# A change to a kernel

A Trainium2 kernel in Tile for eight cores. Each change is traced through the code before it is run; then its result is given, and at the end why.

## The inputs

From the reference program:

~~~python
kernel_name = 'mk_recurrent_d1_jaxref_r8_94d95e'
~~~

The reference program's inputs, by name, type and shape, before any split over the cores:

~~~text
L0_attn_x: bfloat16 [4, 512, 256]
L0_attn_Wq: bfloat16 [256, 2048]
L0_attn_Wk: bfloat16 [256, 512]
L0_attn_Wv: bfloat16 [256, 512]
L0_attn_Wo: bfloat16 [2048, 256]
L0_ffn_gate_w: bfloat16 [16, 256]
L0_ffn_w_gate_up: bfloat16 [16, 256, 352]
L0_ffn_w_down: bfloat16 [16, 176, 256]
L0_ffn_shared_gate_up: bfloat16 [256, 704]
L0_ffn_shared_down: bfloat16 [352, 256]
~~~

## The kernel

This version passes the check below. Parts that the changes do not touch are left out, as marked.

~~~python
import contextlib
import functools
import math
import numpy as np
import concourse.bass as bass
from concourse import mybir
from concourse.libnrt import (
    PhysicalAddress,
    get_dma_mask_from_physical,
    logical_to_physical_core_id,
)
from concourse.masks import make_identity
BF = mybir.dt.bfloat16
HF = mybir.dt.float16
F32 = mybir.dt.float32
AF = mybir.ActivationFunctionType
OP = mybir.AluOpType
AX = mybir.AxisListType
NH = 8
S = 512
NT = 4
D = 256
CAP = 32
FFN_BIAS = 15.0
# ... lines 25 to 36 left out
def rope_tables():
    inv = 1.0 / (10000.0 ** (np.arange(64, dtype=np.float64) / 64.0))
    pos = np.arange(S, dtype=np.float64)
    fr = np.outer(inv, pos)
    fr = np.concatenate([fr, fr], 0)
    sc = (pos + 32.0) / 64.0
    xs = np.where((np.arange(128) % 2 == 0)[:, None], sc[None, :], 1.0 / sc[None, :])
    sgn = np.where(np.arange(128) < 64, -1.0, 1.0)[:, None]
# ... lines 45 to 51 stand in the diff
def route(arm, rank_to, rank_from=None):
    base = arm.logical - arm.logical % 8
    chip = phys_of(arm.node_id_4)[base : base + 8]
# ... lines 55 to 156 stand in the diff
    x, wq, wk, wv, wo = (ins["L0_attn_" + n] for n in ("x", "Wq", "Wk", "Wv", "Wo"))
    gw, wgu, wdn, sgu, sdn = (
        ins["L0_ffn_" + n]
        for n in ("gate_w", "w_gate_up", "w_down", "shared_gate_up", "shared_down")
    )
    out = outs[0]
    V, A, G, T, Y = nc.vector, nc.scalar, nc.gpsimd, nc.tensor, nc.sync
    tab_d = nc.inline_tensor(rope_tables(), name="rope")
    with (
        tc.sbuf_pool(name="const", bufs=1) as cp,
        tc.sbuf_pool(name="work", bufs=3) as wp,
        tc.psum_pool(name="pmm", bufs=2) as pmm,
        tc.psum_pool(name="pss", bufs=4) as pss,
        tc.psum_pool(name="ptr", bufs=2) as ptr,
        tc.sbuf_pool(name="shared", bufs=1) as sh,
        contextlib.ExitStack() as es,
    ):
        yb = sh.tile([128, NT, D], BF, name="yb")
        yo = sh.tile([128, NT, D], BF, name="yo")
        fin = [sh.tile([128, 8, D], BF, name=f"fin{i}") for i in range(NT)]
        tcc = es.enter_context(
            tc.collective(
                replica_groups=[list(range(8))], shared_outs=[yo[:]] + [f[:] for f in fin], sems=5
# ... lines 180 to 182 left out
        ms.enter_context(tc.manual_schedule(engines={ET.PE, ET.Activation, ET.DVE, ET.Pool, ET.SP}))
        def mm(dt=F32, shape=(128, 512)):
            return pmm.tile(list(shape), dt, name="mm", tag="mm")
        def sp_tile(dt=F32, shape=(128, 512)):
            return pss.tile(list(shape), dt, name="sp", tag="sp")
        def tp_tile(dt=BF, shape=(128, 2, 512)):
            return ptr.tile(list(shape), dt, name="tp", tag="tp")
        def sb(shape, dt, name):
            return cp.tile(list(shape), dt, name=name)
        x_sb = sb([128, NT, D], BF, "x_sb")
        Y.dma_start(out=x_sb[:, 0:2], in_=x[0, 0:256].rearrange("(t p) f -> p t f", p=128))
        A.dma_start(out=x_sb[:, 2:4], in_=x[0, 256:512].rearrange("(t p) f -> p t f", p=128))
        gw_sb = sb([16, D], BF, "gw_sb")
        A.dma_start(out=gw_sb[:], in_=gw[:, :])
        wk_sb = sb([128, 2, 256], BF, "wk_sb")
        Y.dma_start(out=wk_sb[:], in_=wk.rearrange("(c p) f -> p c f", p=128))
        wq_sb = [sb([128, 2, 512], BF, f"wq_sb{g}") for g in range(2)]
# ... lines 200 to 210 stand in the diff
        wsrc = sb([128, 512], BF, "wsrc")
        V.memset(wsrc[:], 0.0)
        ones = sb([128, 128], BF, "ones")
        V.memset(ones[:], 1.0)
        warm = sb([128, 1], F32, "warm")
# ... lines 216 to 239 stand in the diff
        idw = sb([16, 24], BF, "idw")
        V.tensor_copy(idw[:, 0:16], idb[0:16, 0:16])
        V.tensor_copy(idw[:, 16:24], idb[0:16, 0:8])
        perm = sb([16, 16], BF, "perm")
        V.tensor_copy(perm[:], idw[:, bass.ds(hv * 8, 16)])
        def warm_pe(n):
            w = sp_tile()
            for _ in range(n):
                T.matmul(w[:], lhsT=wsrc[:, 0:128], rhs=wsrc[:], start=True, stop=True)
        warm_pe(4)
        xT = sb([128, 2, S], BF, "xT")
        st = sb([128, NT, 6], F32, "st")
        mv = sb([128, NT, 2], F32, "mv")
        rstd = sb([128, NT], F32, "rstd")
# ... lines 254 to 256 left out
        xtp = [mm(BF) for _ in range(2)]
        for half in range(2):
            for c in range(2):
                for t in (2 * half, 2 * half + 1):
                    T.transpose(xtp[c][:, t * 128 : (t + 1) * 128], x_sb[:, t, c * 128 : (c + 1) * 128], idb[:])
        for t in range(NT):
            V.bn_stats(st[:, t], x_sb[:, t])
        for t in range(NT):
            V.bn_aggr(mv[:, t], st[:, t])
        for c in range(2):
# ... lines 267 to 272 stand in the diff
        sgu_sb = sb([128, 2, 2, 176], BF, "sgu_sb")
        sgu_v = sgu.rearrange("(c p) (g f) -> p c g f", p=128, g=2)
        for c in range(2):
            G.dma_start(out=sgu_sb[:, c], in_=sgu_v[:, c, :, bass.ds(h2 * 176, 176)])
        gps = mm(F32, (128, 32))
        for c in range(2):
            T.matmul(
# ... lines 280 to 283 left out
        lg = mm(F32, (128, NT + 1, 16))
        for c in range(2):
            T.matmul(lg[:, NT], lhsT=ones[:], rhs=gwT[:, c], start=c == 0, stop=c == 1)
        for t in range(NT):
            for c in range(2):
# ... lines 289 to 308 stand in the diff
        V.tensor_tensor(
            out=ng[:], in0=gsum[:].unsqueeze(1).broadcast_to([128, NT, 16]),
            in1=mv[:, :, 0:1].broadcast_to([128, NT, 16]), op=OP.mult,
        )
        lgs = sb([128, NT, 16], F32, "lgs")
        V.tensor_tensor(out=lgs[:], in0=lg[:, 0:NT], in1=ng[:], op=OP.subtract)
        qr = sb([128, NH, S], HF, "qr")
# ... lines 316 to 324 stand in the diff
        def ev32(n):
            return {"A": 0.06 + n * 0.000833, "V": 0.07 + n / 960.0}
        def ev16(n):
            return {"V": 0.07 + n / 1920.0, "A": 0.06 + n * 0.000833}
        def copy(eng, dst, src):
            if eng == "A":
                A.copy(dst, src)
            else:
                V.tensor_copy(dst, src)
        tiles = {}
        def proj(key, w, cols):
            def f(eng):
                ps = sp_tile()
                tiles[key] = ps
                for c in range(2):
                    T.matmul(ps[:], lhsT=w[:, c, cols : cols + 128], rhs=xnT[:, c], start=c == 0, stop=c == 1)
            return f
        def swap(w, r, hs):
            Y.dma_start(out=w[0:64, hs], in_=r[64:128, hs])
            Y.dma_start(out=w[64:128, hs], in_=r[0:64, hs])
        KE = []
        for h in range(2):
            k = op(f"K{h}", pe(1024), proj(("k", h), wk_sb, h * 128), alloc=["sp"], bias=60)
# ... lines 348 to 359 stand in the diff
        pm1 = sb([128, 32], BF, "pm1")
        ex = sb([128, NT, 16], F32, "ex")
        Pm = sb([128, CAP, 8, NT], BF, "Pm")
# ... lines 363 to 365 left out
        Pc = sb([128, 8, NT, CAP], BF, "Pc")
        def r1(e):
            for t in range(NT):
                V.max(top[:, t], lgs[:, t])
            V.tensor_tensor(
                out=msk[:].rearrange("p e t -> p t e"), in0=lgs[:, :, 0:8],
                in1=top[:, :, 1:2].broadcast_to([128, NT, 8]), op=OP.is_ge,
            )
        def r2(e):
            V.tensor_tensor(
                out=dl[:], in0=lgs[:], in1=top[:, :, 0:1].broadcast_to([128, NT, 16]), op=OP.subtract
            )
            V.tensor_tensor(
                out=dl[:], in0=dl[:], in1=rstd[:].unsqueeze(2).broadcast_to([128, NT, 16]), op=OP.mult
            )
        def fpos(e):
            tiles["pos"] = mm(F32, (128, 64))
            mv2 = msk[:].rearrange("p e t -> p (e t)")
            T.matmul(tiles["pos"][:, 0:32], lhsT=ltri[:], rhs=mv2, start=True, stop=True)
            T.matmul(tiles["pos"][0:1, 32:64], lhsT=ones[:, 0:1], rhs=mv2, start=True, stop=True)
        def fpm1(e):
            V.scalar_tensor_tensor(
                out=pm1[:], in0=tiles["pos"][:, 0:32], scalar=1.0, in1=msk[:].rearrange("p e t -> p (e t)"),
                op0=OP.add, op1=OP.mult,
            )
        def fpm(e):
            V.tensor_tensor(
                out=Pm[:].rearrange("p s e t -> p s (e t)"), in0=iota1[:],
                in1=pm1[:].unsqueeze(1).broadcast_to([128, CAP, 32]), op=OP.is_equal,
            )
        def r3(e):
            V.tensor_reduce(out=sm[:], in_=ex[:], axis=AX.X, op=OP.add)
            V.reciprocal(rs[:], sm[:])
            V.tensor_tensor(
                out=cw[:].rearrange("p e t -> p t e"), in0=ex[:, :, 0:8],
                in1=rs[:].unsqueeze(2).broadcast_to([128, NT, 8]), op=OP.mult,
            )
        def fpc(e):
            G.tensor_tensor(
                out=Pc[:].rearrange("p e t s -> p (e t) s"), in0=Pm[:].rearrange("p s e t -> p (e t) s"),
                in1=cw[:].rearrange("p e t -> p (e t)").unsqueeze(2).broadcast_to([128, 32, CAP]), op=OP.mult,
# ... lines 407 to 409 left out
        def fld(e):
            regs["cnt"] = nc.values_load(
                cnt[:], engines=[ET.PE, ET.Activation, ET.Pool], min_val=0, max_val=128,
                skip_runtime_bounds_check_because="a count of the tokens of one 128-token tile",
            )
        R1 = op("R1", {"V": 0.75}, r1, bias=50)
        R2 = op("R2", {"V": 0.45}, r2, deps=[R1], bias=40)
        POS = op("POS", {"PE": 0.05}, fpos, deps=[R1], alloc=["mm"], bias=50)
        PM1 = op("PM1", {"V": 0.15}, fpm1, deps=[POS], bias=50)
        PM = op("PM", {"V": 0.61}, fpm, deps=[PM1], bias=50)
        CM = op(
            "CM", {"V": 0.13},
            lambda e: V.tensor_reduce(out=cnt[:], in_=tiles["pos"][0:1, 32:64], axis=AX.X, op=OP.max), deps=[PM1, PM],
            free=["mm"], bias=45,
        )
        LD = op("LD", {"PE": 0.4}, fld, deps=[CM], also={"A": 0.4, "G": 0.4}, bias=45)
        EX = op("EX", {"A": 0.15}, lambda e: A.activation(ex[:], dl[:], AF.Exp), deps=[R2], bias=40)
        R3 = op("R3", {"V": 0.7}, r3, deps=[EX], bias=30)
        PC = op("PC", {"G": 2.3}, fpc, deps=[PM, R3])
        QE = []
        for h in range(NH):
            k = op(f"Q{h}", pe(1024), proj(("q", h), wq_sb[h // 4], (h % 4) * 128), alloc=["sp"], bias=25 - h)
            QE.append(
# ... lines 433 to 445 stand in the diff
                ps = sp_tile(F32, (128, 256))
                tiles["v", t] = ps
                for c in range(2):
                    T.matmul(
                        ps[:], lhsT=xnT[:, c, t * 128 : (t + 1) * 128], rhs=wv_sb[:, c], start=c == 0, stop=c == 1
                    )
            def fve(e, t=t):
                if e == "A":
                    A.mul(v_sb[:, t], tiles["v", t][:], 0.5)
                else:
                    V.tensor_scalar(
                        out=v_sb[:, t], in0=tiles["v", t][:], scalar1=0.5, scalar2=None, op0=OP.mult
# ... lines 458 to 481 stand in the diff
        for eh in range(2):
            for c in range(2):
                def fg(e, eh=eh, c=c):
                    gp = mm()
                    tiles["g", eh, c] = gp
                    gv = gp[:].rearrange("p (e t s) -> p e t s", e=4, t=NT)
                    for t in range(NT):
                        T.matmul(
                            gv[:, :, t], lhsT=xn[:, t, c * 128 : (c + 1) * 128], rhs=Pv[:, eh * 4 : eh * 4 + 4, t],
                            start=True, stop=True,
                        )
                k = op(f"GA{eh}{c}", pe(512), fg, deps=[PM], alloc=["mm"], bias=30)
                GE[eh, c] = op(
                    f"GE{eh}{c}", ev32(512),
                    lambda e, eh=eh, c=c: copy(
                        e, XgT[eh][:, c].rearrange("p e s -> p (e s)"), tiles["g", eh, c][:]
                    ),
                    deps=[k], free=["mm"], bias=30,
                )
        PcT = sb([128, 8, 128], BF, "PcT")
        PCTE = []
        for eh in range(2):
            def fp(e, eh=eh):
                tp = tp_tile(BF, (128, 512))
                tiles["pct", eh] = tp
                for a in range(4):
                    T.transpose(
                        tp[:, a * 128 : (a + 1) * 128], Pc[:, eh * 4 + a].rearrange("p t s -> p (t s)"), idb[:]
                    )
            k = op(f"PCT{eh}", pe(512), fp, deps=[PC], alloc=["tp"])
            PCTE.append(
                op(
                    f"PCTE{eh}", ev16(512),
                    lambda e, eh=eh: copy(
                        e, PcT[:, eh * 4 : eh * 4 + 4].rearrange("p e t -> p (e t)"), tiles["pct", eh][:]
                    ),
# ... lines 518 to 523 stand in the diff
        HM, YE, GU, SIL = [], [], [], []
        for e_ in range(8):
            def fgu(e, e_=e_):
                gp = sp_tile()
                tiles["gu", e_] = gp
                for j in range(4):
                    for c in range(2):
                        T.matmul(
                            gp[0:88, j * 128 : (j + 1) * 128],
                            lhsT=gu_sb[e_ // 4][:, e_ % 4, c, j * 88 : j * 88 + 88],
# ... lines 534 to 540 stand in the diff
            SIL.append(
# ... lines 542 to 548 stand in the diff
                op(
                    f"HM{e_}", {"V": 0.34},
                    lambda e, e_=e_: V.tensor_tensor(
                        out=hTs[:, e_], in0=sgs[:, e_], in1=tiles["gu", e_][0:88, 256:512], op=OP.mult
                    ),
                    deps=[SIL[-1]], free=["sp"], bias=FFN_BIAS,
                )
            )
            if e_ % 2:
                def fdn(e, p=e_ // 2):
                    yp = mm()
                    tiles["yp", p] = yp
                    for a in range(2):
                        for j in range(2):
                            T.matmul(
# ... lines 564 to 570 stand in the diff
                        lambda e, p=e_ // 2: copy(
                            e, Ye[:, 2 * p : 2 * p + 2].rearrange("p e f -> p (e f)"), tiles["yp", p][:]
                        ),
                        deps=[k], free=["mm"], bias=FFN_BIAS,
                    )
                )
        hS = sb([88, 2, S], BF, "hS")
        sS = sb([88, 2, S], BF, "sS")
        HSM, SSIL = [], []
        for j in range(2):
            def fsh(e, j=j):
                gs = [sp_tile() for _ in range(2)]
                tiles["sh", j] = gs
                for g in range(2):
                    for c in range(2):
                        T.matmul(
                            gs[g][0:88], lhsT=sgu_sb[:, c, g, j * 88 : j * 88 + 88], rhs=xnT[:, c],
                            start=c == 0, stop=c == 1,
                        )
            k = op(f"SH{j}", pe(2048), fsh, alloc=["sp", "sp"], after=7.0, bias=FFN_BIAS - 2)
# ... lines 591 to 597 stand in the diff
                op(
                    f"HSM{j}", {"V": 0.61},
                    lambda e, j=j: V.tensor_tensor(
                        out=hS[:, j], in0=sS[:, j], in1=tiles["sh", j][1][0:88], op=OP.mult
                    ),
# ... lines 603 to 608 stand in the diff
            for t in range(NT):
                for j in range(2):
                    T.matmul(
# ... lines 612 to 614 left out
            for a in range(8):
                for t in range(NT):
                    T.matmul(
# ... lines 618 to 624 stand in the diff
                free=[] if t < 2 else ["tp"], bias=FFN_BIAS,
            )
            for t in range(NT)
        ]
        cwo = sb([128, 32], F32, "cwo")
        cg = sb([88, S], F32, "cg")
        cu = sb([88, S], F32, "cu")
        cth = sb([88, S], F32, "cth")
        hx2 = sb([88, 2, S], BF, "hx2")
        yx = sb([128, NT, D], F32, "yx")
        yacc = sb([128, NT, D], F32, "yacc")
        def overflow(pg, pu):
            G.tensor_scalar(out=cwo[:], in0=pm1[:], scalar1=float(-CAP), scalar2=0.0, op0=OP.add, op1=OP.max)
            G.tensor_scalar(out=cwo[:], in0=cwo[:], scalar1=1.0, scalar2=None, op0=OP.min)
            G.tensor_tensor(out=cwo[:], in0=cwo[:], in1=cw[:].rearrange("p e t -> p (e t)"), op=OP.mult)
            G.memset(yacc[:], 0.0)
            for a in range(8):
                for j in range(2):
                    for q, ps in ((j, pg), (j + 2, pu)):
                        for c in range(2):
                            T.matmul(
                                ps[0:88], lhsT=gu_sb[a // 4][:, a % 4, c, q * 88 : q * 88 + 88], rhs=xnT[:, c],
                                start=c == 0, stop=c == 1,
                            )
                    A.activation(cth[:], pg[0:88], AF.Tanh, scale=0.5)
                    A.copy(cg[:], pg[0:88])
                    A.copy(cu[:], pu[0:88])
                    G.tensor_tensor(out=cg[:], in0=cg[:], in1=cu[:], op=OP.mult)
                    G.tensor_scalar(out=cth[:], in0=cth[:], scalar1=1.0, scalar2=0.5, op0=OP.add, op1=OP.mult)
                    G.tensor_tensor(out=hx2[:, j], in0=cth[:], in1=cg[:], op=OP.mult)
                for t in range(NT):
                    ps = pg if t % 2 else pu
                    for j in range(2):
                        T.matmul(
                            ps[:, 0:256], lhsT=hx2[:, j, t * 128 : (t + 1) * 128], rhs=dn_sb[:, a, j],
                            start=j == 0, stop=j == 1,
                        )
                    A.mul(yx[:, t], ps[:, 0:256], cwo[:, a * 4 + t : a * 4 + t + 1])
                G.tensor_tensor(out=yacc[:], in0=yacc[:], in1=yx[:], op=OP.add)
            G.tensor_tensor(out=yb[:], in0=yb[:], in1=yacc[:], op=OP.add)
        def fif(e):
            with tc.If(regs["cnt"] > CAP, preferred_fallthrough_block=False):
                overflow(*tiles["ysc"][0:2])
        IF = op(
            "IF", {"PE": 0.5}, fif, deps=YB + [LD, SIL[-1], SSIL[-1]], free=["mm", "mm"],
            also={"A": 0.6, "G": 0.3}, bias=FFN_BIAS,
        )
        def fys(e):
            for arm in tc.SwitchCoreId([ET.Pool]):
                pa, mask = route(arm, arm.logical % 8 ^ 1)
                tcc.remote_dma(
                    yo[:], yb[:], remote_sem=tcc.sems[4], pid=pa.pnc, routing_id=pa.rid, dma_engine_mask=mask
                )
            tcc.wait_inc(tcc.sems[4], 16, acquire=[yo[:]])
        YS = op("YS", {"G": 0.3}, fys, deps=[IF], lat=3.5)
        g = sb([128, NT, D], BF, "g")
        y = sb([128, NT, D], BF, "y")
        th = sb([128, NT, D], BF, "th")
        z = sb([128, NT, D], BF, "z")
        fo = [sb([128, 4, D], BF, f"fo{i}") for i in range(NT)]
        HX = op(
            "HX", {"G": 2.75},
            lambda e: G.tensor_scalar(out=hx[:], in0=x_sb[:], scalar1=0.5, scalar2=None, op0=OP.mult), deps=[PC],
            bias=-100,
        )
        GM = {}
        for t in range(NT - 1, -1, -1):
            a_ = op(
                f"YA{t}", {"G": 0.62, "V": 0.21},
                lambda e, t=t: (V if e == "V" else G).tensor_tensor(
                    out=y[:, t], in0=yb[:, t], in1=yo[:, t], op=OP.add
                ),
                deps=[YS], bias=10,
            )
            b_ = op(
# ... lines 700 to 713 stand in the diff
        NPOOL = {3: 2, 2: 2, 1: 1, 0: 1}
        wops = {}
        prevPV, prevW = [], []
        FIN, SDS, COL = [], [], []
        for b, (i, kv) in enumerate(order):
            n, hpb = 128 * (i + 1), HPB[i]
            d = {}
            def fs(e, b=b, i=i, kv=kv, n=n, hpb=hpb, p=0, d=d):
                if "P" not in d:
                    d["P"] = wp.tile([128, 4, S], BF, name="P", tag="P", bufs=4)
                    d["m"] = wp.tile([128, 4], F32, name="negm", tag="negm", bufs=4)
                    d["l"] = wp.tile([128, 4], F32, name="l", tag="l", bufs=4)
                    d["r"] = wp.tile([128, 4], F32, name="r", tag="r", bufs=4)
                    d["PT"] = wp.tile([128, NT, 512], BF, name="PT", tag="PT", bufs=4)
                    d["at"] = wp.tile([128, 512], BF, name="at", tag="at", bufs=4)
                sp = sp_tile()
                d[p] = sp
# ... lines 731 to 737 stand in the diff
                        sp[:, o + n - 128 : o + n], lhsT=idb[:], rhs=cmask[:], start=False, stop=True,
                        skip_group_check=True,
                    )
            E = []
            for p in range(4 // hpb):
                early = [GU[7]] if (b == 0 and p < 2) else [SSIL[1], SSIL[0]]
                s_ = op(
                    f"S{b}.{p}", pe(hpb * (n + 128)), functools.partial(fs, p=p),
                    deps=[KR[kv]] + [QR[kv * 4 + p * hpb + a] for a in range(hpb)] + early, alloc=["sp"],
                )
                m_ = op(
                    f"M{b}.{p}", {"V": 0.07 + hpb * n / 960.0},
                    lambda e, p=p, d=d, n=n, hpb=hpb: V.tensor_reduce(
                        out=d["m"][:, p * hpb : p * hpb + hpb],
                        in_=d[p][:, 0 : hpb * n].rearrange("p (a n) -> p a n", a=hpb),
                        axis=AX.X, op=OP.max, negate=True,
                    ),
                    deps=[s_],
                )
                for a in range(hpb):
                    E.append(
                        op(
                            f"E{b}.{p}.{a}", {"A": 0.24 + n * 0.000833},
                            lambda e, p=p, a=a, d=d, n=n, hpb=hpb: A.activation(
                                d["P"][:, p * hpb + a, 0:n], d[p][:, a * n : a * n + n], AF.Exp,
# ... lines 763 to 770 stand in the diff
                rc = op(
                    f"RC{b}.{q}", {"V": 0.08},
                    lambda e, q=q, d=d: V.reciprocal(d["r"][:, 2 * q : 2 * q + 2], d["l"][:, 2 * q : 2 * q + 2]),
                    deps=E[2 * q : 2 * q + 2],
                )
# ... lines 776 to 786 stand in the diff
            PVs = []
            for jp in range((i + 2) // 2):
                j0, nj = 2 * jp, min(2, i + 1 - 2 * jp)
                def ft(e, d=d, j0=j0, nj=nj, jp=jp):
                    tp = tp_tile()
                    d["tp", jp] = tp
                    for c in range(4):
                        for jj in range(nj):
                            T.transpose(
                                tp[:, jj, c * 128 : (c + 1) * 128],
                                d["P"][:, c, (j0 + jj) * 128 : (j0 + jj + 1) * 128], idb[:],
                            )
                def fpv(e, d=d, j0=j0, nj=nj, i=i, kv=kv):
                    if j0 == 0:
                        d["pv"] = mm()
                    for j in range(j0, j0 + nj):
                        T.matmul(
                            d["pv"][:], lhsT=v_sb[:, j, kv * 128 : (kv + 1) * 128], rhs=d["PT"][:, j],
                            start=j == 0, stop=j == i,
                        )
                t_ = op(f"T{b}.{jp}", pe(4 * nj * 128), ft, deps=N, alloc=["tp"])
                te = op(
                    f"TE{b}.{jp}", ev16(nj * 512),
                    lambda e, d=d, j0=j0, nj=nj, jp=jp: copy(e, d["PT"][:, j0 : j0 + nj], d["tp", jp][:, 0:nj]),
                    deps=[t_], free=["tp"],
                )
                PVs.append(
                    op(
                        f"PV{b}.{jp}", pe(nj * 512), fpv, deps=[te] + VE + PVs[-1:] + prevPV,
                        alloc=["mm"] if jp == 0 else [],
# ... lines 817 to 819 left out
            at_ = op(
                f"AT{b}", ev32(512), lambda e, d=d: copy(e, d["at"][:], d["pv"][:]), deps=PVs[-1:], free=["mm"]
            )
            def fw(e, d=d, i=i, kv=kv):
                if kv == 0:
                    wops[i] = mm(F32, (128, 256))
# ... lines 826 to 842 left out
                lambda e, i=i, zt=zt: (V if e == "V" else G).tensor_tensor(
                    out=z[:, i], in0=zt[:], in1=hx[:, i], op=OP.add
                ),
# ... lines 846 to 875 left out
~~~

## The check

Each version is built for the chip and then run in the instruction-level simulator with its race detector on. The run must end, and the outputs must be finite and agree with the reference within bounds. A version can fail by a data race, a semaphore race, a deadlock, NaN or inf, wrong values, a read of memory that it has not written, or a refusal by the build. The simulator fills memory that was never written with NaN and refuses most reads of bytes that still belong to an earlier tile. Tile gives a tile its slot at its first write; tiles of one tag take their slots in the order in which the code first writes them, while other ready work may be reordered; a deadlock over slots is found when the kernel is built. The race detector takes semaphore waits and drains, with what follows from them, as order. Queue order serves between TensorE's matmuls and transposes, except in the row-tile case below; on another engine it does not order a compute instruction's write after an earlier compute instruction's read, whatever the distance. It also counts as data races, when nothing orders them, two engines on one PSUM bank and 32-partition quadrant, reads included; two matmuls from different row tiles of one tiling mode into one bank and quadrant; and two Pool instructions in which different Q7 cores both read or both write the same 16 partitions, the cores being counted from each operand's start partition. A wait on an engine's compute instruction covers its earlier compute instructions. Most reads of SBUF or PSUM bytes last written under another tensor's name are refused, padding included.

## Change 1, to the kernel above

~~~diff
--- before.py
+++ after.py
@@ -45,7 +45,7 @@
     ks = 1.0 / math.sqrt(128.0)
     cq, sq = np.cos(fr) * xs, np.sin(fr) * xs * sgn
     ck, sk = np.cos(fr) / xs * ks, np.sin(fr) / xs * sgn * ks
-    return np.stack([cq, sq, ck, sk], 1).astype(np.float32)
+    return np.stack([cq, sq, ck, sk], 1).astype(np.float16)
 @functools.cache
 def phys_of(node):
     return [logical_to_physical_core_id(lg, node, trn_type="TRN2") for lg in range(128)]
@@ -55,102 +55,47 @@
     ps = chip[arm.logical % 8 if rank_from is None else rank_from]
     pd = chip[rank_to]
     return PhysicalAddress.from_phys(pd), get_dma_mask_from_physical(ps, pd)
+ORDER = """
+V3:P Q5:P VE3:A R1:V Q7:P LGU:S QE5:V Q6:P QE7:A POS:P Q1:P R2:V RQC5:G QE6:A PM1:V K1:P EX:A PM:V QE1:A V0:P
+RQC7:G SWQ3:S KE1:A Q2:P RQC6:V CM:V VE0:A R3:V GA01:P TB1:A RQC1:G GA00:P LDN:S Q0:P QE2:V Q4:P RKC1:G QE0:V
+GE01:A K0:P RQC0:V QE4:A V2:P RQC2:G GA11:P RQS6:V KE0:A SWQ2:S Q3:P VE2:V GE11:A RKC0:V V1:P PC:G SH0:P RQA6:V
+QE3:A SWK:S RQC4:V VE1:A RQC3:V GE00:A RQS7:V SH1:P SSIL0:A SWQ1:S RQA7:V HSM0:V GA10:P HX:G SSIL1:A PCT0:P
+RQS5:V LSD:S GU0:P GE10:A HSM1:V SWQ0:S GU3:P PCTE0:A RQA5:V GU7:P SIL0:A RKS1:V SIL3:A HM0:V WO:S GU5:P SIL7:A
+RQS2:V GU6:P HM7:V RQS4:G SIL5:A HM3:V PCT1:P SIL6:A HM5:V GU4:P RQA2:G PCTE1:V GU2:P RQS1:V SIL4:A RQA4:V GU1:P
+SIL2:A RQS0:G HM4:V LD:P HM2:V DN2:P SIL1:A HM6:V TB2:A HM1:V DN3:P RQA1:G RKA1:V YE2:V S3.2:P S3.0:P RQA0:G
+M3.2:V S3.1:P YE3:A DN0:P M3.0:V E3.2.0:A S3.3:P M3.1:V RQS3:G DN1:P E3.0.0:A M3.3:V S1.3:P E3.1.0:A YE0:V
+RKS0:G S1.2:P E3.3.0:A S1.1:P RC3.0:V M1.2:V YE1:A RQA3:G S1.0:P M1.1:V E1.2.0:A SC:P M1.3:V E1.1.0:A M1.0:V
+E1.3.0:A RC3.1:V RKA0:V N3.3:G E1.0.0:A N3.1:V RC1.1:V N3.0:V N1.2:V S0.0:P YB2:V YB1:A S0.2:P YB3:A M0.0:V
+N3.2:G S0.3:P S0.1:P M0.2:V E0.0.0:A M0.1:V N1.3:G T3.1:P E0.2.0:A T3.0:P M0.3:V E0.1.0:A S2.3:P S2.0:P TE3.0:V
+E0.3.0:A S2.2:P RC0.0:V M2.3:V N0.1:G TE3.1:A S5.0:P RC0.1:V N0.0:V N0.2:V E2.3.0:A M2.0:V M5.0:V S6.0:P
+E2.0.0:A N0.3:G YB0:V E5.0.1:A S2.1:P M6.0:V IF:P M2.1:V S4.1:P E6.0.2:A T0.0:P M2.2:V YS:G E6.0.3:A E2.1.0:A
+RC1.0:V T0.1:P M4.1:V S5.1:P N1.1:A RC2.0:V TE0.0:V N2.1:G S7.0:P E2.2.0:A N1.0:V PV0.0:P N2.0:V TE0.1:V
+E6.0.1:A T1.0:P E6.0.0:A RC2.1:V M5.1:V E4.1.0:A N2.2:G T1.1:P E5.0.0:A N2.3:V PV0.1:P TE1.0:V E5.1.0:A S4.0:P
+YA2:G E5.1.1:A TE1.1:V PV1.0:P AT0:A YA3:G RC5.1:V M4.0:V PV1.1:P TH2:A N5.2:G E4.1.1:A T2.0:P RC6.0:V RC5.0:V
+M7.0:V AT1:A T2.1:P TE2.0:V W0:P N6.0:G TH3:A E7.0.0:A W1:P GM3:V N5.0:G E4.0.1:A N6.1:V TE2.1:V PV2.0:P
+E4.0.0:A Z13:V N5.3:G PV2.1:P E7.0.1:A RC4.1:V RC4.0:V PV3.0:P N5.1:V N4.3:V N4.2:A AT2:V PV3.1:P Z23:G N4.1:A
+T5.0:P RC7.0:V N4.0:V AT3:A N7.1:V N7.0:G RC6.1:V GM2:V T4.0:P E7.0.3:A N6.2:V SD3:G TE5.0:A W2:P N6.3:G TE4.0:V
+W3:P YA0:G E7.0.2:A PV4.0:P YA1:G Z12:V TH0:A T6.0:P RC7.1:V Z22:V AT4:A N7.2:G PV5.0:P N7.3:V GM0:V TH1:A
+TE6.0:V W4:P SD2:G CO3:G AT5:A GM1:V T7.0:P W5:P TE7.0:V PV6.0:P Z11:V AT6:A PV7.0:P Z21:V SD1:G W6:P AT7:A
+CO2:G W7:P Z10:V Z20:V SD0:G CO1:V CO0:V
+"""
 class Sched:
-    W = {"PE": 1.0, "V": 2.0, "A": 1.2, "G": 1.0, "SP": 1.0}
-    LAT = {"PE": 0.2, "V": 0.13, "A": 0.1, "G": 0.1, "SP": 0.0}
-    def __init__(self, slots):
-        self.ops, self.slots = [], dict(slots)
-    def op(self, name, alts, fn, deps=(), alloc=(), free=(), after=0.0, lat=None, bias=0.0, also=None):
-        o = dict(
-            name=name, alts=alts, fn=fn, deps=[d for d in deps], alloc=list(alloc), free=list(free), after=after,
-            lat=lat, bias=bias, also=also or {}, idx=len(self.ops),
-        )
-        self.ops.append(o)
-        return o
+    ENGINE = {"P": "PE", "V": "V", "A": "A", "G": "G", "S": "SP"}
+    def __init__(self):
+        self.ops = {}
+    def op(self, name, alts, fn, deps=()):
+        assert name not in self.ops
+        self.ops[name] = (alts, fn, [d for d in deps])
+        return name
     def run(self):
-        succ = {o["idx"]: [] for o in self.ops}
-        for o in self.ops:
-            for d in o["deps"]:
-                succ[d["idx"]].append(o)
-        for o in reversed(self.ops):
-            o["bl"] = min(o["alts"].values()) + max(
-                [s["bl"] + (o["lat"] if o["lat"] is not None else 0.1) for s in succ[o["idx"]]], default=0.0
-            )
-        free_at = {e: 0.0 for e in self.LAT}
-        avail = dict(self.slots)
-        releases = []
-        pending = list(self.ops)
-        done = []
-        t = 0.0
-        while pending:
-            for r in [r for r in releases if r[0] <= t + 1e-9]:
-                avail[r[1]] += 1
-                releases.remove(r)
-            progress = False
-            for e in self.LAT:
-                if free_at[e] > t + 1e-9:
-                    continue
-                best = None
-                for o in pending:
-                    if e not in o["alts"]:
-                        continue
-                    r = o["after"]
-                    ok = True
-                    for d in o["deps"]:
-                        if "end" not in d:
-                            ok = False
-                            break
-                        if d["lat"] is not None:
-                            lat = d["lat"]
-                        else:
-                            lat = self.LAT[d["eng"]]
-                            if d["eng"] == "PE" and e == "PE":
-                                lat = 0.0
-                        r = max(r, d["end"] + lat)
-                    if not ok or r > t + 1e-9:
-                        continue
-                    need = {}
-                    for a in o["alloc"]:
-                        need[a] = need.get(a, 0) + 1
-                    if any(avail[a] < n for a, n in need.items()):
-                        continue
-                    if any(
-                        max(free_at[e2], t) + du * self.W[e2] < t + o["alts"][e] * self.W[e] - 1e-9
-                        for e2, du in o["alts"].items()
-                        if e2 != e
-                    ):
-                        continue
-                    key = o["bl"] + o["bias"]
-                    if best is None or key > best[0]:
-                        best = (key, o)
-                if best is None:
-                    continue
-                o = best[1]
-                pending.remove(o)
-                o["eng"], o["start"], o["end"] = e, t, t + o["alts"][e]
-                free_at[e] = o["end"]
-                for e2, du in o["also"].items():
-                    free_at[e2] = max(free_at[e2], t) + du
-                for a in o["alloc"]:
-                    avail[a] -= 1
-                for f in o["free"]:
-                    releases.append((o["end"] + 0.1, f))
-                done.append(o)
-                progress = True
-            if not progress:
-                nxt = [x for x in free_at.values() if x > t + 1e-9] + [r[0] for r in releases]
-                nxt += [o["after"] for o in pending if o["after"] > t + 1e-9]
-                nxt += [
-                    d["end"] + (d["lat"] if d["lat"] is not None else x)
-                    for d in done for x in (0.0, self.LAT[d["eng"]])
-                    if d["end"] + (d["lat"] if d["lat"] is not None else x) > t + 1e-9
-                ]
-                assert nxt, [o["name"] for o in pending]
-                t = min(nxt)
-        done.sort(key=lambda o: (o["start"], o["idx"]))
-        for o in done:
-            o["fn"](o["eng"])
-        return done
+        done = set()
+        for tok in ORDER.split():
+            name, e = tok.split(":")
+            alts, fn, deps = self.ops[name]
+            assert self.ENGINE[e] in alts and done.issuperset(deps), name
+            fn(self.ENGINE[e])
+            done.add(name)
+        assert len(done) == len(self.ops)
 def kernel(tc, ins, outs):
     nc = tc.nc
     ET = mybir.EngineType
@@ -200,11 +145,13 @@
         wqv = wq.rearrange("(c p) f -> p c f", p=128)
         Y.dma_start(out=wq_sb[0][:], in_=wqv[:, :, 0:512])
         tab = sb([128, 4, 512], HF, "tab")
+        A.dma_start(out=tab[:, 2:4], in_=tab_d[:, 2:4])
         gu_sb = [sb([128, 4, 2, 352], BF, f"gu_sb{g}") for g in range(2)]
         dn_sb = sb([88, 9, 2, D], BF, "dn_sb")
         Y.dma_start(out=wq_sb[1][:], in_=wqv[:, :, 512:1024])
         wv_sb = sb([128, 2, 256], BF, "wv_sb")
         Y.dma_start(out=wv_sb[:], in_=wv.rearrange("(c p) f -> p c f", p=128))
+        Y.dma_start(out=tab[:, 0:2], in_=tab_d[:, 0:2])
         Y.dma_start(out=gu_sb[0][:], in_=wgu[0:4].rearrange("e (c p) f -> p e c f", p=128))
         wo_sb = sb([128, NH, D], BF, "wo_sb")
         hv = V.partition_id() % 2
@@ -216,24 +163,11 @@
         A.activation(warm[:], ones[:, 0:1], AF.Exp)
         idb = sb([128, 128], BF, "idb")
         make_identity(nc, idb[:])
-        G.dma_start(out=tab[:, 2:4], in_=tab_d[:, 2:4])
-        G.dma_start(out=tab[:, 0:2], in_=tab_d[:, 0:2])
-        cmask = sb([128, 128], BF, "cmask")
-        G.memset(cmask[:], 0.0)
-        G.affine_select(
-            out=cmask[:], in_=cmask[:], compare_op=OP.is_ge, fill=-1.0e30,
-            base=0, pattern=[[-1, 128]], channel_multiplier=1,
-        )
         ltri = sb([128, 128], BF, "ltri")
         G.memset(ltri[:], 1.0)
         G.affine_select(
             out=ltri[:], in_=ltri[:], compare_op=OP.is_gt, fill=0.0,
             base=0, pattern=[[1, 128]], channel_multiplier=-1,
-        )
-        iota1 = sb([128, CAP, 32], BF, "iota1")
-        G.iota(
-            iota1[:], pattern=[[1, CAP], [0, 32]], base=1, channel_multiplier=0,
-            allow_small_or_imprecise_dtypes=True,
         )
         idh = sb([128, 128], HF, "idh")
         V.tensor_copy(idh[:], idb[:])
@@ -267,6 +201,17 @@
             A.copy(xT[:, c], xtp[c][:])
         V.tensor_scalar(out=ve[:], in0=mv[:, :, 1], scalar1=1e-5, scalar2=None, op0=OP.add)
         G.tensor_tensor(out=rstd[:], in0=ve[:], in1=pw[:], op=OP.pow)
+        iota1 = sb([128, CAP, 32], BF, "iota1")
+        G.iota(
+            iota1[:], pattern=[[1, CAP], [0, 32]], base=1, channel_multiplier=0,
+            allow_small_or_imprecise_dtypes=True,
+        )
+        cmask = sb([128, 128], BF, "cmask")
+        G.memset(cmask[:], 0.0)
+        G.affine_select(
+            out=cmask[:], in_=cmask[:], compare_op=OP.is_ge, fill=-1.0e30,
+            base=0, pattern=[[-1, 128]], channel_multiplier=1,
+        )
         hx = sb([128, NT, D], BF, "hx")
         pid = G.partition_id()
         h2 = pid % 2
@@ -289,20 +234,34 @@
                 T.matmul(
                     lg[:, t], lhsT=xT[:, c, t * 128 : (t + 1) * 128], rhs=gwT[:, c], start=c == 0, stop=c == 1
                 )
-        warm_pe(5)
+        warm_pe(2)
         xn = sb([128, NT, D], HF, "xn")
+        nmr = sb([128, 1], F32, "nmr")
+        V.scalar_tensor_tensor(
+            out=nmr[:], in0=mv[:, 3, 0:1], scalar=-1.0, in1=rstd[:, 3:4], op0=OP.mult, op1=OP.mult
+        )
         for t in range(NT):
-            V.tensor_scalar(
-                out=xn[:, t], in0=x_sb[:, t], scalar1=mv[:, t, 0:1], scalar2=rstd[:, t : t + 1],
-                op0=OP.subtract, op1=OP.mult,
-            )
+            if t == 3:
+                A.activation(xn[:, t], x_sb[:, t], AF.Identity, scale=rstd[:, t : t + 1], bias=nmr[:])
+            else:
+                V.tensor_scalar(
+                    out=xn[:, t], in0=x_sb[:, t], scalar1=mv[:, t, 0:1], scalar2=rstd[:, t : t + 1],
+                    op0=OP.subtract, op1=OP.mult,
+                )
         xnT = sb([128, 2, S], HF, "xnT")
-        xnp = [sp_tile(HF) for _ in range(2)]
-        for c in range(2):
-            for t in range(NT):
-                T.transpose(xnp[c][:, t * 128 : (t + 1) * 128], xn[:, t, c * 128 : (c + 1) * 128], idh[:])
-        A.copy(xnT[:, 0], xnp[0][:])
-        V.tensor_copy(xnT[:, 1], xnp[1][:])
+        for hf in range(2):
+            xnp = sp_tile(HF, (128, 2, 256))
+            for t in range(2):
+                for c in range(2):
+                    T.transpose(
+                        xnp[:, c, t * 128 : (t + 1) * 128], xn[:, hf * 2 + t, c * 128 : (c + 1) * 128], idh[:]
+                    )
+            if hf == 1:
+                warm_pe(2)
+            if hf == 0:
+                A.copy(xnT[:, :, 0:256], xnp[:])
+            else:
+                V.tensor_copy(xnT[:, :, 256:512], xnp[:])
         gsum = sb([128, 16], F32, "gsum")
         V.tensor_copy(gsum[:], lg[:, NT])
         ng = sb([128, NT, 16], F32, "ng")
@@ -316,9 +275,12 @@
         qw = sb([128, NH, S], HF, "qw")
         kr = sb([128, 2, S], HF, "kr")
         kw = sb([128, 2, S], HF, "kw")
+        qc = sb([128, NH, S], HF, "qc")
+        kc = sb([128, 2, S], HF, "kc")
         v_sb = sb([128, NT, 256], BF, "v_sb")
-        sc = Sched({"sp": 4, "mm": 2, "tp": 2})
-        op = sc.op
+        sc = Sched()
+        def op(name, alts, fn, deps=(), **model):
+            return sc.op(name, alts, fn, deps)
         C = 0.000517
         def pe(cols):
             return {"PE": cols * C}
@@ -348,12 +310,19 @@
             KE.append(
                 op(f"KE{h}", ev32(512), lambda e, h=h: copy(e, kr[:, h], tiles["k", h][:]), deps=[k], free=["sp"], bias=60)
             )
-        SWK = op("SWK", {"SP": 1.1}, lambda e: swap(kw, kr, slice(0, 2)), deps=KE, lat=2.6, bias=100)
-        def late_weights(e):
+        SWK = op("SWK", {"SP": 1.1}, lambda e: swap(kw, kr, slice(0, 2)), deps=KE, lat=2.0, bias=100)
+        def ld_dn(e):
             Y.dma_start(out=dn_sb[:, 0:8], in_=wdn.rearrange("e (c p) f -> p e c f", p=88))
+        def ld_gu(e):
             Y.dma_start(out=gu_sb[1][:], in_=wgu[4:8].rearrange("e (c p) f -> p e c f", p=128))
+        def ld_sdn(e):
             Y.dma_start(out=dn_sb[:, 8], in_=sdn.rearrange("(c p) f -> p c f", p=88))
-        LW = op("LW", {"SP": 1.7}, late_weights, deps=[KE[0]], lat=5.0, bias=50)
+        def ld_wo(e):
+            Y.dma_start(out=wo_sb[:], in_=wo.rearrange("(h p) f -> p h f", p=128))
+        LDN = op("LDN", {"SP": 2.2}, ld_dn, lat=2.0)
+        LGU = op("LGU", {"SP": 2.2}, ld_gu, lat=2.0)
+        LSD = op("LSD", {"SP": 0.6}, ld_sdn, lat=2.0)
+        WO = op("WO", {"SP": 1.6}, ld_wo, lat=2.0, bias=-10)
         top = sb([128, NT, 8], F32, "top")
         msk = sb([128, 8, NT], BF, "msk")
         dl = sb([128, NT, 16], F32, "dl")
@@ -433,13 +402,12 @@
                 op(f"QE{h}", ev32(512), lambda e, h=h: copy(e, qr[:, h], tiles["q", h][:]), deps=[k], free=["sp"], bias=25 - h)
             )
         SWQ = [
-            op("SWQ0", {"SP": 1.1}, lambda e: swap(qw, qr, slice(0, 4)), deps=QE[0:4], lat=3.2, bias=60),
+            op(
+                f"SWQ{p}", {"SP": 1.1}, lambda e, p=p: swap(qw, qr, slice(2 * p, 2 * p + 2)), deps=QE[2 * p : 2 * p + 2],
+                lat=2.0, bias=40,
+            )
+            for p in range(4)
         ]
-        WO = op(
-            "WO", {"SP": 0.6}, lambda e: Y.dma_start(out=wo_sb[:], in_=wo.rearrange("(h p) f -> p h f", p=128)),
-            after=6.0, lat=5.0, bias=-100,
-        )
-        SWQ.append(op("SWQ1", {"SP": 1.1}, lambda e: swap(qw, qr, slice(4, 8)), deps=QE[4:8], lat=3.2, bias=60))
         VE = []
         for t in range(NT):
             def fv(e, t=t):
@@ -458,24 +426,24 @@
                     )
             k = op(f"V{t}", pe(512), fv, alloc=["sp"])
             VE.append(op(f"VE{t}", ev32(256), fve, deps=[k], free=["sp"]))
-        def rmul(r, ci, h):
+        def rmul(o, r, ci, h):
             def f(e):
-                (V if e == "V" else G).tensor_tensor(out=r[:, h], in0=r[:, h], in1=tab[:, ci], op=OP.mult)
+                (V if e == "V" else G).tensor_tensor(out=o[:, h], in0=r[:, h], in1=tab[:, ci], op=OP.mult)
             return f
         def radd(r, w, h):
             def f(e):
                 (V if e == "V" else G).tensor_tensor(out=r[:, h], in0=r[:, h], in1=w[:, h], op=OP.add)
             return f
-        RV, RVG = {"V": 0.34}, {"V": 0.34, "G": 0.98}
+        RV = {"V": 0.34, "G": 0.98}
         KR, QR = [], []
         for h in range(2):
-            c = op(f"RKC{h}", RV, rmul(kr, 2, h), deps=[KE[h], SWK])
-            s_ = op(f"RKS{h}", RVG, rmul(kw, 3, h), deps=[SWK])
-            KR.append(op(f"RKA{h}", RV, radd(kr, kw, h), deps=[c, s_]))
+            c = op(f"RKC{h}", RV, rmul(kc, kr, 2, h), deps=[KE[h]])
+            s_ = op(f"RKS{h}", RV, rmul(kw, kw, 3, h), deps=[SWK])
+            KR.append(op(f"RKA{h}", RV, radd(kc, kw, h), deps=[c, s_]))
         for h in range(NH):
-            c = op(f"RQC{h}", RVG, rmul(qr, 0, h), deps=[QE[h], SWQ[h // 4]])
-            s_ = op(f"RQS{h}", RVG, rmul(qw, 1, h), deps=[SWQ[h // 4]])
-            QR.append(op(f"RQA{h}", RV, radd(qr, qw, h), deps=[c, s_]))
+            c = op(f"RQC{h}", RV, rmul(qc, qr, 0, h), deps=[QE[h]])
+            s_ = op(f"RQS{h}", RV, rmul(qw, qw, 1, h), deps=[SWQ[h // 2]])
+            QR.append(op(f"RQA{h}", RV, radd(qc, qw, h), deps=[c, s_]))
         XgT = [sb([128, 2, 4, 128], BF, f"XgT{g}") for g in range(2)]
         Pv = Pm[:].rearrange("p s e t -> p e t s")
         GE = {}
@@ -518,6 +486,7 @@
                     deps=[k], free=["tp"],
                 )
             )
+        TB1 = op("TB1", {"A": 1.38}, lambda e: A.activation(warm[:], ones[:, 0:1], AF.Silu), deps=[EX])
         Ye = sb([128, 8, D], BF, "Ye")
         sgs = sb([88, 8, 256], BF, "sgs")
         hTs = sb([88, 8, 256], BF, "hTs")
@@ -534,7 +503,7 @@
                             rhs=XgT[e_ // 4][:, c, e_ % 4], start=c == 0, stop=c == 1,
                         )
             k = op(
-                f"GU{e_}", pe(1024), fgu, deps=[GE[e_ // 4, 0], GE[e_ // 4, 1]] + ([LW] if e_ >= 4 else []),
+                f"GU{e_}", pe(1024), fgu, deps=[GE[e_ // 4, 0], GE[e_ // 4, 1]] + ([LGU] if e_ >= 4 else []),
                 alloc=["sp"], bias=FFN_BIAS,
             )
             GU.append(k)
@@ -542,7 +511,7 @@
                 op(
                     f"SIL{e_}", {"A": 0.275},
                     lambda e, e_=e_: A.activation(sgs[:, e_], tiles["gu", e_][0:88, 0:256], AF.Silu),
-                    deps=[k, EX], bias=FFN_BIAS,
+                    deps=[k, TB1], bias=FFN_BIAS,
                 )
             )
             HM.append(
@@ -564,7 +533,7 @@
                                 yp[:, a * 256 : a * 256 + 256], lhsT=hTs[:, 2 * p + a, j * 128 : (j + 1) * 128],
                                 rhs=dn_sb[:, 2 * p + a, j], start=j == 0, stop=j == 1,
                             )
-                k = op(f"DN{e_ // 2}", pe(1024), fdn, deps=[HM[-1], HM[-2], LW], alloc=["mm"], bias=FFN_BIAS)
+                k = op(f"DN{e_ // 2}", pe(1024), fdn, deps=[HM[-1], HM[-2], LDN], alloc=["mm"], bias=FFN_BIAS)
                 YE.append(
                     op(
                         f"YE{e_ // 2}", ev32(512),
@@ -591,7 +560,7 @@
             SSIL.append(
                 op(
                     f"SSIL{j}", {"A": 0.48}, lambda e, j=j: A.activation(sS[:, j], tiles["sh", j][0][0:88], AF.Silu),
-                    deps=[k, EX], bias=FFN_BIAS,
+                    deps=[k, TB1], bias=FFN_BIAS,
                 )
             )
             HSM.append(
@@ -603,6 +572,7 @@
                     deps=[SSIL[-1]], free=["sp", "sp"], bias=FFN_BIAS,
                 )
             )
+        TB2 = op("TB2", {"A": 1.38}, lambda e: A.activation(warm[:], ones[:, 0:1], AF.Exp), deps=SIL + SSIL)
         def fsc(e):
             ysc = [mm() for _ in range(2)] + [tp_tile(F32, (128, 256)) for _ in range(2)]
             tiles["ysc"] = ysc
@@ -618,7 +588,7 @@
                         ysc[t][:, 0:256], lhsT=PcT[t * 32 : t * 32 + 32, a], rhs=Ye[t * 32 : t * 32 + 32, a],
                         start=False, stop=a == 7, tile_position=(t * 32, 0), skip_group_check=True,
                     )
-        SC = op("SC", {"PE": 4096 * C + 0.3}, fsc, deps=HSM + YE + PCTE, alloc=["mm", "mm", "tp", "tp"], bias=FFN_BIAS)
+        SC = op("SC", {"PE": 4096 * C + 0.3}, fsc, deps=HSM + YE + PCTE + [LSD], alloc=["mm", "mm", "tp", "tp"], bias=FFN_BIAS)
         YB = [
             op(
                 f"YB{t}", ev32(256), lambda e, t=t: copy(e, yb[:, t], tiles["ysc"][t][:, 0:256]), deps=[SC],
@@ -700,14 +670,12 @@
                 f"TH{t}", {"A": 0.31}, lambda e, t=t: A.activation(th[:, t], y[:, t], AF.Tanh, scale=0.5), deps=[a_],
                 bias=10,
             )
-            c_ = op(
-                f"T1{t}", {"V": 0.14},
-                lambda e, t=t: V.tensor_scalar(out=th[:, t], in0=th[:, t], scalar1=1.0, scalar2=None, op0=OP.add),
+            GM[t] = op(
+                f"GM{t}", {"V": 0.34},
+                lambda e, t=t: V.scalar_tensor_tensor(
+                    out=g[:, t], in0=th[:, t], scalar=1.0, in1=y[:, t], op0=OP.add, op1=OP.mult
+                ),
                 deps=[b_], bias=10,
-            )
-            GM[t] = op(
-                f"GM{t}", {"V": 0.2},
-                lambda e, t=t: V.tensor_tensor(out=g[:, t], in0=th[:, t], in1=y[:, t], op=OP.mult), deps=[c_], bias=10,
             )
         order = [(i, kv) for i in range(NT - 1, -1, -1) for kv in range(2)]
         HPB = {3: 1, 2: 1, 1: 2, 0: 4}
@@ -731,7 +699,7 @@
                 for a in range(hpb):
                     hh, o = kv * 4 + p * hpb + a, a * n
                     T.matmul(
-                        sp[:, o : o + n], lhsT=qr[:, hh, i * 128 : (i + 1) * 128], rhs=kr[:, kv, 0:n],
+                        sp[:, o : o + n], lhsT=qc[:, hh, i * 128 : (i + 1) * 128], rhs=kc[:, kv, 0:n],
                         start=True, stop=True,
                     )
                     T.matmul(
@@ -763,8 +731,16 @@
                                 bias=d["m"][:, p * hpb + a : p * hpb + a + 1],
                                 accum_out=d["l"][:, p * hpb + a : p * hpb + a + 1],
                             ),
-                            deps=[m_] + SSIL + SIL, free=["sp"] if a == hpb - 1 else [],
+                            deps=[m_, TB2], free=["sp"] if a == hpb - 1 else [],
                         )
+                    )
+            def fnorm(e, c, d, n):
+                if e == "A":
+                    A.mul(d["P"][:, c, 0:n], d["P"][:, c, 0:n], d["r"][:, c : c + 1])
+                else:
+                    (V if e == "V" else G).tensor_scalar(
+                        out=d["P"][:, c, 0:n], in0=d["P"][:, c, 0:n], scalar1=d["r"][:, c : c + 1],
+                        scalar2=None, op0=OP.mult,
                     )
             N = []
             for q in range(2):
@@ -776,11 +752,8 @@
                 for c in (2 * q, 2 * q + 1):
                     N.append(
                         op(
-                            f"N{b}.{c}", {"G": 0.26 + n * 0.0025, "V": 0.13 + n / 3840.0},
-                            lambda e, c=c, d=d, n=n: (V if e == "V" else G).tensor_scalar(
-                                out=d["P"][:, c, 0:n], in0=d["P"][:, c, 0:n], scalar1=d["r"][:, c : c + 1],
-                                scalar2=None, op0=OP.mult,
-                            ),
+                            f"N{b}.{c}", {"G": 0.26 + n * 0.0025, "V": 0.07 + n / 3840.0, "A": 0.2 + n * 0.000833},
+                            functools.partial(fnorm, c=c, d=d, n=n),
                             deps=[rc],
                         )
                     )
~~~

### Trace

1. Hunks in order.
 - `rope_tables` returns float16.
 - `Sched` drops its timing model; `ORDER` now fixes call order and engine for every op, with asserts on engine and dependencies.
 - `tab` loads move from Pool to the A and Y queues.
 - `cmask` and `iota1` move later on Pool.
 - `nmr` is new; `xn` tile 3 goes to ScalarE.
 - `xnp` becomes two `[128, 2, 256]` halves.
 - `qc` and `kc` are new; the rotation product goes there and the scores read them.
 - `LW` splits into `LDN`, `LGU`, `LSD`; `WO` moves; SWQ becomes four swaps.
 - `TB1` and `TB2` write `warm`.
 - `T1` folds into `GM`; `N` may run on A.

2. Is the new `tab` load legal on a hardware queue? The Trainium skill's DMA page ties casting to GpSimd. `astype(np.float16)` makes the source match the HF `tab`, so no cast remains. The largest entries come from (511+32)/64 = 8.5 and 1/0.5 = 2, well inside fp16. The four planes are all written, 2:4 and 0:2, before `RQC5`.

3. The ScalarE form of `xn`: `nmr = (mean * -1) * rstd`, then Identity(rstd*x + nmr) = (x - mean)*rstd. `nmr` is [128, 1] F32, written in full just before use. Scale and bias as per-partition operands are what that engine takes. The values agree.

4. `xnp`: for hf=0, t is 0, 1 and c is 0, 1, giving four 128-column blocks that fill all 512 HF elements, 1 KiB of one bank. The copy to `xnT[:, :, 0:256]` keeps (c, token) order. hf=1 takes tokens 256 to 511. `warm_pe(2)` writes another sp tile; with w, xnp0, xnp1, w there are at most four, and the readers of the halves wait on nothing later. No unwritten byte is read.

5. Rotation. Formerly `qr` was overwritten in place after its swap. Now `RQC` writes `qc[:, h]` from `qr`, `RQS` scales `qw`, and `RQA` adds into `qc`. `fs` reads `qc` and `kc`. Does any head reach `fs` unsummed? S3.2 uses head 6: RQA6 and RKA1 stand earlier. S0.0 uses head 0: RQA0 and RKA0 stand earlier. S6.0 needs heads 0 to 3: RQA3 is earlier. Since nothing writes `qr` after QE, the dropped SWQ dependency of RQC is harmless.

6. The asserts. Pairs of SWQ: SWQ3 after QE6, QE7; SWQ2 after QE4, QE5; SWQ1 after QE2, QE3; SWQ0 after QE0, QE1. GU7 follows GE10, GE11 and LGU. DN2 follows HM5, HM4; DN3 follows HM7, HM6. TB2 follows SIL1, the last SIL. SC follows YE1, PCTE1, HSM1 and LSD. IF follows YB0. T3.1 follows N3.2. RC5.1 follows E5.1.1. Engines: RQA2:G is allowed since `RV` now has G; N1.1:A is allowed by the new alternative. The dependencies of Z, W, SD and CO stand in lines left out.

7. mm and tp slots, two each. GA01, GA00 fill mm; GE01 frees one for GA11; GE11 and GE00 come before GA10. DN2/DN3 and DN0/DN1 are evacuated before SC takes two mm and two tp. PV0.0 comes after IF; PV1.0 is the second; AT0 and AT1 precede W0. PV3.0 comes after Z13. For tp, T3.x finds YB2 and YB3 earlier, and T0.x, T1.x and T2.x each find the previous pair's TE earlier. Both close.

8. sp slots, four. SH0 needs two with Q3 and V1 live: exactly four. SH1 follows QE3 and VE1. GU6 is the fourth with GU3, GU7, GU5; GU1 is the fourth with GU6, GU4, GU2. Then S2.1 leaves S2.2, S5.0, S6.0 and S2.1 live, because `E5.0.1` comes before `E5.0.0` and S5.0 is still unread in part. `S4.1` is a fifth. It must await E2.1.0 or another E that is written later.

9. Can those E run? `E6.0.2` precedes E2.1.0 on A and first-writes a `P` tile. `P` has `bufs=4`: b=3 was released by T3.0, taken by b=5; b=1, 0, 2, 5 are held. The next release is b=0, through T0.1, which PE has behind S4.1. Under a strictly in-order reading of both queues, S4.1 awaits E2.1.0, E2.1.0 stands behind E6.0.2, E6.0.2 awaits T0.1, and T0.1 stands behind S4.1: a cycle.

10. Is the reading strict? Only first writes of one tag are kept in code order; other ready work may move. T0.0 and T0.1 write tp tiles whose slots are free after TE3.0 and TE3.1, and N0.0 to N0.3 are written earlier, so they are ready and can pass S4.1. Likewise E2.1.0 writes into b=2's P, which already owns its slot, and needs only M2.1 and TB2, so it can pass E6.0.2. Either move breaks the cycle. What `manual_schedule` over five engines forbids is not shown, so this remains the main doubt.

11. Later sp needs: S5.1 awaits E2.2.0, behind N1.1, whose RC1.0 stands before M4.1 on V; fine. S7.0 awaits E6.0.1 and E6.0.0, which need M6.0 and TB2. S4.0 follows E5.0.0. `PT`: the fifth first write, TE5.0, has b=0 and b=3 released by PV0.1 and PV3.1. `negm`, `l` and `r`: M7.0 follows E2.2.0, E4.1.0 follows RC1.0, RC5.1 follows N3.2.

12. Remaining places. `TB1` and `TB2` write `warm`, which no printed line reads, and only steer the table. `GM` computes (th+1)*y as before. `fnorm` on A scales by `d["r"]` per partition in SBUF. `dn_sb[:, 8]` comes from LSD, which SC now names. `cmask` and `iota1` are filled on Pool before PM and S read them. `qc` and `kc` add 10 KiB; the printed tiles come to about 196 KiB against roughly 208 KiB, with some lines unseen.

13. Weighing: values, types and first reads agree, and Tile makes the waits for the moved loads. The riskiest new access is E6.0.2's first write of `P` while S4.1 lacks an sp slot; ready T0.0, T0.1 or E2.1.0 relieve it unless both queues are held strictly in order, in which case the build would find a deadlock. The forecast is a pass, with that deadlock as the alternative.

Verdict before the run: it passes the check (chance of passing: 62 in 100).

### Result

The version deadlocked.

~~~text
concourse.bass_interp.DeadlockException: Deadlock detected!
Tile sp_1082 (needed by I-1083, InstMatmult from kernel.py::701) is waiting for a slot of tag 'sp' (without tag= or offset=, a tile's tag is its name) of pool 'pss' (bufs=4); all of that tag's slots are held by sp_758, sp_771, sp_788, sp_801.
Tile P_782 (needed by I-1087, InstActivation from kernel.py::729) is waiting for a slot of tag 'P' (without tag= or offset=, a tile's tag is its name) of pool 'work' (bufs=4); all of that tag's slots are held by P_616, P_700, P_744, P_765.
If the tiles on a line above must be live at the same time, raise bufs= for their tag or give some of them another tag.
Core 0, ins I-1084, InstMatmult from kernel.py::705 deadlocked waiting for instruction I-1083, InstMatmult from kernel.py::701 to start in instruction I-1084
Core 0, ins I-1085, InstMatmult from kernel.py::701 deadlocked waiting for instruction I-1084, InstMatmult from kernel.py::705 to start in instruction I-1085
Core 0, ins I-1085, InstMatmult from kernel.py::701 deadlocked waiting for instruction I-1083, InstMatmult from kernel.py::701 to start in instruction I-1085
Core 0, ins I-1086, InstMatmult from kernel.py::705 deadlocked waiting for instruction I-1083, InstMatmult from kernel.py::701 to start in instruction I-1086
Core 0, ins I-1086, InstMatmult from kernel.py::705 deadlocked waiting for instruction I-1084, InstMatmult from kernel.py::705 to start in instruction I-1086
Core 0, ins I-1089, InstMatmult from kernel.py::768 deadlocked waiting for instruction I-1086, InstMatmult from kernel.py::705 to start in instruction I-1089
Core 0, ins I-1090, InstMatmult from kernel.py::768 deadlocked waiting for instruction I-1089, InstMatmult from kernel.py::768 to start in instruction I-1090
Core 0, ins I-1091, InstMatmult from kernel.py::768 deadlocked waiting for instruction I-1089, InstMatmult from kernel.py::768 to start in instruction I-1091
[cut]
~~~

## Trying a fix

Step 9 found this cycle; step 10's escapes fail. `sp_1082` (I-1083) is `S4.1`'s tile; `P_782` (I-1087) is `E6.0.2`'s. The message is cut. The repair must put `E2.1.0` ahead of `E6.0.2`; placing `T0.1` before both `E6.0.2` and `YS` costs no buffer.

~~~diff
--- before.py
+++ after.py
@@ -69,6 +69,6 @@
 N3.2:G S0.3:P S0.1:P M0.2:V E0.0.0:A M0.1:V N1.3:G T3.1:P E0.2.0:A T3.0:P M0.3:V E0.1.0:A S2.3:P S2.0:P TE3.0:V
 E0.3.0:A S2.2:P RC0.0:V M2.3:V N0.1:G TE3.1:A S5.0:P RC0.1:V N0.0:V N0.2:V E2.3.0:A M2.0:V M5.0:V S6.0:P
-E2.0.0:A N0.3:G YB0:V E5.0.1:A S2.1:P M6.0:V IF:P M2.1:V S4.1:P E6.0.2:A T0.0:P M2.2:V YS:G E6.0.3:A E2.1.0:A
-RC1.0:V T0.1:P M4.1:V S5.1:P N1.1:A RC2.0:V TE0.0:V N2.1:G S7.0:P E2.2.0:A N1.0:V PV0.0:P N2.0:V TE0.1:V
+E2.0.0:A N0.3:G YB0:V E5.0.1:A S2.1:P M6.0:V IF:P M2.1:V E2.1.0:A S4.1:P T0.0:P T0.1:P E6.0.2:A M2.2:V YS:G E6.0.3:A
+RC1.0:V M4.1:V S5.1:P N1.1:A RC2.0:V TE0.0:V N2.1:G S7.0:P E2.2.0:A N1.0:V PV0.0:P N2.0:V TE0.1:V
 E6.0.1:A T1.0:P E6.0.0:A RC2.1:V M5.1:V E4.1.0:A N2.2:G T1.1:P E5.0.0:A N2.3:V PV0.1:P TE1.0:V E5.1.0:A S4.0:P
 YA2:G E5.1.1:A TE1.1:V PV1.0:P AT0:A YA3:G RC5.1:V M4.0:V PV1.1:P TH2:A N5.2:G E4.1.1:A T2.0:P RC6.0:V RC5.0:V
~~~

`E2.1.0` needs only `M2.1` and `TB2`, so it frees the sp slot for `S4.1`; `T0.0` and `T0.1` then free b=0's `P` for `E6.0.2`. Only ScalarE's order changes, and no space is added. Later claims by `S5.1`, `S7.0`, `E4.1.0`, `S4.0` and `E7.0.0` each find their release earlier on the other queue. The risk is a second fault, such as a race or a refused read, which the deadlock kept from showing. Chance of passing: 77 in 100.

The patched version passed the check.

The run confirms that the new order passes this check; it was not run on a chip. The patch cures the fault for the check and gives up only the lead of `E6.0.2` and `E6.0.3` over `E2.1.0` on ScalarE. "The repair must put `E2.1.0` ahead of `E6.0.2`" is too strong: `T0.0` and `T0.1` ahead of `S4.1` also break the cycle. The new place of `T0.1` in `ORDER` passes no other PE op, so it changes no queue's order; the move of `E2.1.0` is what breaks the cycle. The try is also wrong that each later claim finds its release earlier: the releases for `S5.1`, `S7.0` and `E4.1.0`, which are `E2.2.0`, `E6.0.0` and `T1.1`, stand after those claims in `ORDER`. They still come, because nothing ahead of them on their own queues waits for the claim.

## Why change 1 failed

`tc.manual_schedule` names PE and ScalarE, so each keeps the order in which `ORDER` calls its ops, and a first write that waits for a slot holds everything behind it. Before the change `Sched.run` chose that order. It counted `sp`, `mm` and `tp` but never `P`, so no count of `P` protected these lines; the order it happened to choose did. The new `run` asserts engines and `deps` and counts no slots.

On a chip. The build stops while the instructions are being ordered, so no program exists and nothing reaches a chip.

The trace in hindsight. Step 10 went wrong. Step 9 had derived the cycle; step 10 then let T0.0 and T0.1 "pass S4.1" and E2.1.0 "pass E6.0.2", assuming that ready work on one queue may move. The printed `ms.enter_context(tc.manual_schedule(engines={ET.PE, ET.Activation, ET.DVE, ET.Pool, ET.SP}))` names both engines. Step 10 left open what that call forbids and still rested the forecast on the looser reading. The general freedom to reorder was applied where the code had taken ordering over, and step 13 inherited the error.

Step 6's assertion checks are sound but say nothing about slots: `done.issuperset(deps)` tests the listed `deps` only. No step noted that deleting `avail` and `releases` removed the kernel's own slot accounting. That count would not have held S4.1 back here, since it took a score tile's slot as free after the `E` with `a == hpb - 1`, and E5.0.1 stands ahead of S4.1 while E5.0.0 has still to read the tile.

Step 12's "about 196 KiB" is given without addends and supports nothing. The slot counts of steps 8 and 9 agree with the message. The patched version changes nothing but `ORDER` and passes, so the values, types and first reads that the trace accepted held in the check.

To carry over. When a fixed issue list under `tc.manual_schedule` replaces a scheduler that counted slots, walk each queue strictly in order and count every tag, including those like `P` that the old model left out. A first write that waits must not stand ahead of the op that frees the slot another queue needs, if its own slot is freed only behind that other queue's wait.
